# A change to a kernel

A Trainium2 kernel in raw Bass. Each change is traced through the code before it is run; then its result is given, and at the end why.

## The inputs

From the reference program:

~~~python
kernel_name = 'mk_adj_preln_d2_adj_r2_26a72e'
_drawn_inputs = setup_inputs
def setup_inputs(seed: int=0):
    np.random.seed(seed)
    _w = jnp.asarray
    def _rec_inputs():
        import jax
        import jax.numpy as jnp
        _gk = jax.random.key(seed)
        x = -0.000929 + 1 * jax.random.normal(jax.random.fold_in(_gk, 1), (8192, 128), jnp.float32)
        _a = jax.random.bernoulli(jax.random.fold_in(_gk, 2), 0.00195312, (8192, 8192))
        _a = jnp.logical_or(_a, jnp.swapaxes(_a, -1, -2))
        _a = jnp.logical_or(_a, jnp.eye(8192, dtype=bool))
        adj = _a.astype(jnp.int32)
        return (x, adj)
    x, adj = _rec_inputs()
    def _L0_gnn_setup():
        import jax, jax.numpy as jnp
        import numpy as np
        N = 4096
        IN = 128
        OUT = 128
        THR = 0.0001
        ALPHA = 0.2
        NEG = -1000000000.0
        key = jax.random.key(seed)
        k1, k2, k3, k4 = jax.random.split(key, 4)
        inp = jax.random.normal(k1, (N, IN), jnp.float32)
        W = jax.random.normal(k2, (IN, OUT), jnp.float32) * (1.414 * np.sqrt(2.0 / (IN + OUT)))
        a = jax.random.normal(k3, (2 * OUT, 1), jnp.float32) * (1.414 * np.sqrt(2.0 / (2 * OUT + 1)))
        adj = jax.random.randint(k4, (N, N), 0, 2, jnp.int32)
        return {'input': inp, 'W': W, 'a': a, 'adj': adj, 'M': N}
    _L0_gnn_all = _L0_gnn_setup()
    _L0_gnn_in = {k: v for k, v in _L0_gnn_all.items() if k in ('W', 'a')}
    del _L0_gnn_all
    def _L1_gnn_setup():
        import jax, jax.numpy as jnp
        import numpy as np
        ALPHA = 0.2
        NEG_INF = -9000000000000000.0
        key = jax.random.key(seed)
        k1, k2, k3, k4 = jax.random.split(key, 4)
        N, F_IN, F_OUT = (4096, 128, 128)
        h = jax.random.normal(k1, (N, F_IN), dtype=jnp.float32)
        adj = jax.random.randint(k2, (N, N), 0, 2, dtype=jnp.int32)
        W = jax.random.normal(k3, (F_IN, F_OUT), dtype=jnp.float32) * (1.414 / np.sqrt(F_IN))
        a = jax.random.normal(k4, (2 * F_OUT, 1), dtype=jnp.float32) * (1.414 / np.sqrt(2 * F_OUT))
        return {'h': h, 'adj': adj, 'W': W, 'a': a}
    _L1_gnn_all = _L1_gnn_setup()
    _L1_gnn_in = {k: v for k, v in _L1_gnn_all.items() if k in ('W', 'a')}
    del _L1_gnn_all
    return {'x': x, 'adj': adj, 'L0_gnn_W': _L0_gnn_in['W'], 'L0_gnn_a': _L0_gnn_in['a'], 'L1_gnn_W': _L1_gnn_in['W'], 'L1_gnn_a': _L1_gnn_in['a']}
def setup_inputs(seed=0):
    import zlib
    import numpy as np
    out = dict(_drawn_inputs(seed))
    spreads = {}
    factors = {'L1_gnn_a': 8.0}
    for name, (base, spread) in spreads.items():
        noise = np.random.default_rng([zlib.crc32(name.encode()), seed]).standard_normal(out[name].shape)
        drawn = base * np.exp(spread * noise) if base else spread * noise
        out[name] = jnp.asarray(drawn.astype(out[name].dtype))
    for name, factor in factors.items():
        out[name] = (out[name] * factor).astype(out[name].dtype)
    return out
~~~

## The kernel

This version passes the check below. Parts that the changes do not touch are left out, as marked.

~~~python
from contextlib import ExitStack
import concourse.bass as bass
from concourse import mybir
ALU = mybir.AluOpType
ACT = mybir.ActivationFunctionType
AX = mybir.AxisListType
F32 = mybir.dt.float32
BF16 = mybir.dt.bfloat16
U8 = mybir.dt.uint8
U16 = mybir.dt.uint16
I32 = mybir.dt.int32
N = 8192
F = 128
P = 128
T = N // P
FZ = F + 1
HZ = F + 3
ALPHA = 0.2
# ... lines 19 to 25 left out
ACCS = 3
# ... lines 27 to 30 left out
QT = T // Q
QN = QT * P
XP = 8
XQ = 4
UN = 6
LEAD = 4
LOOPS = (T - LEAD) // UN
G = 8
GW = G * P
NG = T // G
BK = 4
HALVES = 2
COLS = 2
LC = N // BK // COLS
CT = T // COLS
SBT = 8
# ... lines 47 to 54 stand in the diff
FOLDS = 8
CB = CH // P
STEEP = 200.0
FAST_SPREAD = 85.0
SHIFT = 30.0
# ... lines 60 to 62 left out
def kernel_program(nc, x, adj, W0, a0, W1, a1, out):
    ctx = ExitStack()
    def sb(name, shape, dt=F32):
        return ctx.enter_context(nc.sbuf_tensor(name, shape, dt))
# ... lines 67 to 69 left out
    def sem(name):
        if name not in sems:
            sems[name] = ctx.enter_context(nc.semaphore(name))
        return sems[name]
    with ctx:
# ... lines 75 to 78 left out
        r_row = part(N, N)
# ... lines 80 to 83 left out
        h_all = sb("h_all", [P, T, HZ])
# ... lines 85 to 95 left out
        mean, var, std, rstd, tmp, invalid = [sb(nm, [P, T]) for nm in
# ... lines 97 to 112 left out
        rho_col = sb("rho_col", [P, T])
        r_col = sb("r_col", [P, T])
        low_exp = sb("low_exp", [P, 2])
        at_risk = sb("at_risk", [P, T])
        path = sb("path", [P, 1], I32)
        lin = sb("lin", [P, T])
# ... lines 119 to 125 stand in the diff
        v_part = sb("v_part", [P, NC])
        v_top = sb("v_top", [P, 4])
# ... lines 128 to 131 left out
        scale = sb("scale", [P, UN])
# ... lines 133 to 142 left out
        turn = [bank(0, 2), bank(2, 2)]
        acc = [bank(4 + i) for i in range(ACCS)]
        spare = bank(7)
        x_mid = nc.dram_tensor("x_mid", [N, F], F32, kind="Internal").ap()
        h_mid = nc.dram_tensor("h_mid", [N, F], F32, kind="Internal").ap()
# ... lines 148 to 154 stand in the diff
        edges = part(2 * N, ER * SBT * GW // 4)
        edge_words = edges.rearrange("p (s b h i) -> p s h b i", s=ER, b=SBT, h=HALVES)
        edge_bytes = edges.bitcast(U8).rearrange("p (s b n k) -> p s b k n", s=ER, b=SBT, k=BK)
        edge_blocks = edges.bitcast(U8).rearrange("p (s w) -> p s w", s=ER)
        adj_in = [part(4 * N - (NA - i) * LC, LC).bitcast(I32) for i in range(NA)]
        assert 2 * N + ER * SBT * GW // 4 <= 4 * N - NA * LC
# ... lines 161 to 167 stand in the diff
        index_made = sem(p + "index_made")
        set_up = sem(p + "vector_set_up")
        x_loaded = [sem(p + f"x_loaded{i}") for i in range(XP)]
# ... lines 171 to 181 left out
        h_kept = [sem(p + f"h_kept{i}") for i in range(2)]
# ... lines 183 to 192 left out
        diag_ready = sem(p + "diag_ready")
        r_spread = sem(p + "r_spread")
        r_turned = sem(p + "r_turned")
        rows_ready = sem(p + "rows_ready")
        r_stored = sem(p + "r_stored")
        r_loaded = sem(p + "r_loaded")
        mean_ready = sem(p + "mean_ready")
        mean_done = sem(p + "mean_done")
        risk_ready = sem(p + "risk_ready")
# ... lines 202 to 208 stand in the diff
        quartered = sem(p + "counts_quartered")
        counted = sem(p + "counted")
# ... lines 211 to 217 stand in the diff
        x_stored = sem(p + "x_stored")
        out_stored = sem(p + "out_stored")
        x_all = part(N, N).rearrange("p (t f) -> p t f", f=F)
        at = 4 * N
        wTs = [part(at + i * GW, GW) for i in range(RING)]
        at += RING * GW
        xr, hr, yy, ye = [part(at + i * GW, GW) for i in range(4)]
        at += 4 * GW
        assert at <= 5 * N
        zTs = [yy, ye]
# ... lines 228 to 233 stand in the diff
            return ap.rearrange("p (t f) -> p t f", t=G)
        def eight_of(ap, i):
            return ap.rearrange("(g p t) f -> g p t f", g=NG, p=P)[i]
        def quarters(ap, i):
            c, t = divmod(i * TP, CT)
            four = ap.rearrange("(c b t j) f -> c b j t f", c=COLS, b=BK, j=BP)
            return [(slice(b * BP, (b + 1) * BP), four[c, b, :, t:t + TP, :]) for b in range(BK)]
        def part_of(layer, i):
            return slice(i * TP, (i + 1) * TP)
# ... lines 243 to 249 left out
        r_ps = bank(4, 2)
# ... lines 251 to 254 left out
        def acc_tile(g, k):
            b = bank(g % 2 * (G // 2) + k // 2)
            return b[:, k % 2 * 256:k % 2 * 256 + FZ]
        def sums_of(g):
            four = bank(g % 2 * (G // 2), G // 2).rearrange("p (k c) -> p k c", c=256)
# ... lines 260 to 267 stand in the diff
            r = n % PIECES
            h, k, a = r // (BK * BK), r // BK % BK, r % BK
            return g, c, h, k, a
        def load_piece(pool, n):
# ... lines 272 to 274 left out
            column = ((g * G + 2 * k + h) * BK + a) * COLS + c
# ... lines 276 to 278 left out
        def mask_piece(act, n):
            g, c, h, k, a = piece(n)
            act.wait_ge(adj_in_loaded[n % NA], 16 * (n // NA + 1))
            if n >= PIECES and k == 0 and a == 0:
                act.wait_ge(turned, turn_number(n // PIECES - 1, h, SUBS - 1))
            into = cnt[g % 2][:, a, 2 * k + h, c:c + 1] if n < NG * COLS * PIECES else None
            nc.scalar.activation(pack_bytes[h][:, k, a], adj_in[n % NA], ACT.Sigmoid, bias=half_step[:, 0:1], scale=STEEP,
# ... lines 286 to 300 stand in the diff
            steps = [0]
            def step(ins):
# ... lines 303 to 305 left out
            def indices(c, t0, t1):
                for b in range(BK):
                    q = slice(b * BP, (b + 1) * BP)
# ... lines 309 to 317 left out
            indices(0, 0, G)
            pool.wait_ge(x_loaded[XP // 2 - 1], 16 * BK)
            for n in range(len(PASSES) * PIECES):
                load_piece(pool, n)
                if n == 2:
                    pool.wait_ge(x_loaded[XP - 1], 16 * BK)
# ... lines 324 to 344 stand in the diff
                for q, block in quarters(x, g):
                    sp.dma_start(tiles(xr)[q], block).then_inc(xr_loaded, 16)
# ... lines 347 to 415 stand in the diff
            def deviation(layer, no, c):
                act.wait_ge(var_ready[layer], no + 1)
# ... lines 418 to 427 left out
            def keep_h(i):
                if i < NG - 1:
                    act.wait_ge(x_stored, 16 * (i + 1))
                for half in range(2):
# ... lines 432 to 435 left out
                    into = tiles(ye)[:, half * TP // 2:(half + 1) * TP // 2, :] if i < NG - 1 \
                        else h_all[:, half_of(i, half), 0:F]
                    nc.scalar.activation(into, ps[:, :, 0:F], ACT.Identity).then_inc(h_kept[1], 1)
            def elu(g):
                act.wait_ge(acc_read, g + 1)
                if g >= 1:
                    act.wait_ge(h1_stored, 16 * g)
# ... lines 443 to 448 stand in the diff
                nc.scalar.activation(r_col[:], lin[:], ACT.Exp, scale=ALPHA - 1.0).then_inc(r_ready, 1)
                nc.scalar.activation(D_col[:], d, ACT.Exp, scale=ALPHA, bias=exp_bias[:, 0:1])
# ... lines 451 to 459 stand in the diff
                if i == 6:
                    deviation(0, 1, slice(T // 2, T))
                if i in zT_at:
                    keep_first_zT(zT_at[i])
                if i == PIECES - 2:
                    exps(0)
# ... lines 466 to 471 stand in the diff
                        keep_zT(s // COLS - 2)
                    mask_piece(act, s * PIECES + i)
                    if s % COLS == 0 and s >= 4 and i == PIECES - 1:
                        keep_h(s // COLS - 2)
                    if s % COLS == 1 and s >= 3 and i == BK * BK:
                        elu((s - 3) // COLS)
            elu(NG - 1)
            deviation(1, NG - 1, part_of(1, NG - 1))
# ... lines 480 to 484 left out
        def tensor_fast(pe):
            def join_counts(g):
                pe.wait_ge(quartered, g + 1)
                for a in range(BK):
                    last = nc.tensor.matmul(counts_at(g), rows_of[:, a, :], quarter_counts[:, a, :],
                                            start=False, stop=(a == BK - 1), skip_group_check=True)
                last.then_inc(counted, 1)
# ... lines 492 to 501 left out
            def turn_z(layer, i):
# ... lines 503 to 506 left out
                for t in range(TP):
                    last = nc.tensor.transpose(zT_ps(layer, i)[:, t * P:(t + 1) * P], z[:, t, :], ident[:])
                last.then_inc(z_turned[layer], 1)
            def products(layer, i):
                zT = zTs[i % 2] if layer == 0 else yy
                pe.wait_ge(zT_ready[layer], i + 1)
                for half in range(2):
                    if layer == 0 and i >= 1:
                        pe.wait_ge(h_kept[0], 2 * i - 1 + half)
                    for t in range(TP // 2):
                        b = half * TP // 2 + t
                        last = nc.tensor.matmul(h_ps(layer, i, half)[:, t, :], zT[:, b * P:(b + 1) * P],
                                                W_exts[layer][:, 0:HZ], start=True, stop=True)
                    last.then_inc(h_done[layer], 1)
            def spread(layer):
# ... lines 522 to 527 left out
                for i in range(2):
                    c = slice(i * 512, (i + 1) * 512)
                    last = nc.tensor.matmul(r_ps[:, c], ones[:], r_diag[:, c], start=True, stop=True)
                last.then_inc(r_spread, 1)
                nc.tensor.transpose(rT_ps[0:T, 0:P], r_col[:], ident[:]).then_inc(r_turned, 1)
            def sum_tiles(layer, g):
                for j in range(T):
                    m = (layer * NG + g) * T + j
                    if j == 0 and layer * NG + g >= 2:
                        pe.wait_ge(acc_read, layer * NG + g - 1)
                        pe.wait_ge(h_kept[1], 2 * (g - 1) if layer == 0 else 2 * NG)
                    if g == 0 and j % (T // FOLDS) == 0:
                        pe.wait_ge(h_folded, layer * FOLDS + j // (T // FOLDS) + 1)
                    pe.wait_ge(formed, m + 1)
                    for k in range(G):
                        last = nc.tensor.matmul(acc_tile(g, k), wTs[m % RING][:, k * P:(k + 1) * P], h_all[:, j, 0:FZ],
                                                start=(j == 0 and k % 2 == 0), stop=(j == T - 1), skip_group_check=True)
                    last.then_inc(summed, 1)
# ... lines 546 to 579 left out
        def vector_fast(dve):
# ... lines 581 to 589 left out
            def statistics(source, i):
                for t in range(TP):
                    last = nc.vector.bn_stats(st[:, i * TP + t, :], source[:, t, :])
# ... lines 593 to 609 left out
            def normalise(layer, i, source, into, t0=0, t1=TP):
                for t in range(t0, t1):
                    b = i * TP + t
                    last = nc.vector.tensor_scalar(into[:, t, :], source[:, t, :], mean[:, b:b + 1],
                                                   rstd[:, b:b + 1], ALU.subtract, ALU.mult)
                if t1 == TP:
                    last.then_inc(z_ready[layer], 1)
            def x_part(i):
                return x_all[:, part_of(0, i), :]
            def first_statistics(i):
                dve.wait_ge(x_loaded[i], 16 * BK)
# ... lines 621 to 626 left out
            def keep_h(i):
                for half in range(2):
                    dve.wait_ge(h_done[0], 2 * i + half + 1)
                    nc.vector.tensor_copy(h_all[:, half_of(i, half), :], h_ps(0, i, half)).then_inc(h_kept[0], 1)
            def extreme_values(layer):
                sd = sds[layer]
                d = sd[:, :, 1]
                if layer == 0:
                    dve.wait_ge(h_kept[0], 2 * XP)
# ... lines 636 to 645 left out
                nc.vector.tensor_reduce(extremes[:, 2:3], invalid[:], AX.X, ALU.max).then_inc(extremes_ready, 1)
# ... lines 647 to 651 left out
                nc.vector.tensor_copy(top[:], spread_ps[:, P:P + 1])
                nc.vector.tensor_copy(flag[:, 1:2], spread_ps[:, P + 2:P + 3])
# ... lines 654 to 666 stand in the diff
                if layer == 1:
                    dve.wait_ge(r_stored, 16)
                nc.vector.tensor_copy(r_rows[0:T, :], rT_ps[0:T, 0:P]).then_inc(rows_ready, 1)
            def judge(layer):
                link(nc.vector.tensor_tensor(flag[:, 2:3], top[:], low[:], ALU.subtract))
# ... lines 672 to 674 left out
                else:
# ... lines 676 to 678 left out
                    link(nc.vector.tensor_scalar(flag[:, 1:2], risk_ps[:, 0:1], 0.0, None, ALU.is_gt))
                    link(nc.vector.tensor_tensor(verdict[:], verdict[:], flag[:, 1:2], ALU.max))
# ... lines 681 to 688 stand in the diff
                nc.vector.tensor_tensor(h_all[:, c, 0:F], h_all[:, c, 0:F], D[:, c].to_broadcast([P, T // FOLDS, F]),
                                        ALU.mult).then_inc(h_folded, 1)
            def scales(g):
                mine = slice(g * G, (g + 1) * G)
                nc.vector.tensor_scalar(fl[:], r_col[:, mine], low_exp[:, 1:2], low_exp[:, 0:1], ALU.max, ALU.mult)
                dve.wait_ge(summed, (g + 1) * T)
                link(nc.vector.tensor_scalar(inv[:], sums_of(g), SMALL, None, ALU.max))
                nc.vector.scalar_tensor_tensor(at_risk[:, mine], sums_of(g), THR * 1.001, fl[:], ALU.mult, ALU.is_gt)
# ... lines 697 to 703 stand in the diff
                cols = slice(k * F, (k + 1) * F)
                return nc.vector.scalar_tensor_tensor(yy[:, cols], acc_tile(g, k)[:, 0:F], inv[:, k:k + 1],
                                                      hr[:, cols], ALU.mult, ALU.add)
            def finish_0(g, step):
                if step == 0:
                    scales(g)
                elif step == 1:
                    for k in range(G // 2):
                        scaled(g, k)
                elif step == 2:
                    for k in range(G // 2, G):
                        last = scaled(g, k)
                    last.then_inc(acc_read, 1)
# ... lines 717 to 719 left out
                elif step == 4:
                    dve.wait_ge(xr_loaded, 16 * BK * (g + 1))
                    nc.vector.tensor_tensor(ye, ye, xr, ALU.add).then_inc(out_ready, 1)
# ... lines 723 to 732 left out
            def finish_1(g):
# ... lines 734 to 737 left out
                dve.wait_ge(res_loaded, (g + 1) * 16)
                for k in range(G):
                    cols = slice(k * F, (k + 1) * F)
                    last = nc.vector.scalar_tensor_tensor(xr[:, cols], mean_row[:], fl[:, k:k + 1], xr[:, cols],
                                                          ALU.mult, ALU.add)
                link(last)
                if g >= 1:
                    dve.wait_ge(out_stored, g * 16 * BK)
                for k in range(G):
                    cols = slice(k * F, (k + 1) * F)
                    last = nc.vector.scalar_tensor_tensor(xo[:, cols], acc_tile(g, k)[:, 0:F], inv[:, k:k + 1],
                                                          xr[:, cols], ALU.mult, ALU.add)
                last.then_inc(acc_read, 1)
# ... lines 751 to 783 stand in the diff
            nc.vector.memset(a_threes[1][:, 2:3], 1.0)
            nc.vector.memset(ones[:], 1.0).then_inc(set_up, 1)
            link(nc.vector.memset(rows_of[:], 0.0))
            dve.wait_ge(ident_made, 2)
            link(nc.vector.tensor_reduce(one_each[:], ident[:].rearrange("p (b i) -> p i b", b=BK), AX.X, ALU.add))
            for a in range(BK):
                nc.vector.tensor_copy(rows_of[:, a, a * BP:(a + 1) * BP], one_each[:])
            keep_WT(0)
            for i in range(XP // 2):
                last = first_statistics(i)
# ... lines 794 to 828 left out
            dve.wait_ge(exps_ready, 1)
            fold(0, 0)
# ... lines 831 to 838 stand in the diff
                        keep_rows(0)
                    if g == 0 and j == 2:
                        judge(0)
                    if g == 0 and j in turn_late:
# ... lines 843 to 851 stand in the diff
            for step in range(9):
                finish_0(NG - 1, step)
# ... lines 854 to 857 left out
            dve.wait_ge(h_kept[1], 2 * NG)
            fold(1, 0)
# ... lines 860 to 866 stand in the diff
                        keep_rows(1)
                    if g == 0 and j == 2:
                        nc.vector.tensor_reduce(flag[:, 0:1], at_risk[:], AX.X, ALU.max).then_inc(risk_ready, 1)
                        link(nc.vector.tensor_reduce(z_sum_all, z_sums[:], AX.X, ALU.add))
                        nc.vector.tensor_scalar(mean_cols, ones[:], z_sum_all, 1.0 / N, ALU.mult, ALU.mult)\
                            .then_inc(mean_ready, 1)
                    if g == 0 and j == 12:
                        dve.wait_ge(mean_done, 1)
                        nc.vector.tensor_copy(mean_row[:], mean_ps[:, 0:F])
# ... lines 876 to 883 stand in the diff
            with nc.Block() as block:
# ... lines 885 to 899 left out
        def general_prepare(layer, x_in, W_in, a_in):
            first = layer == 0
            x_all = weights[0].rearrange("p (t f) -> p t f", f=F)
            hn = weights[1].rearrange("p (t f) -> p t f", f=F)
            at = 4 * N
# ... lines 905 to 908 left out
            mean, var, std, rstd, tmp, d_valid, invalid = [part(at + i * T, T) for i in range(7)]
# ... lines 910 to 931 left out
            def wait(eng, sm, per_layer, value):
                eng.wait_ge(sm, layer * per_layer + value)
            x_loaded = [sem(n + f"x_loaded{i}") for i in range(XQ)]
# ... lines 935 to 946 left out
            h_kept = sem(n + "h_kept")
# ... lines 948 to 959 left out
            def sync_rows(sp):
# ... lines 961 to 963 left out
                for i in range(XQ):
                    c = slice(i * TQ, (i + 1) * TQ)
                    sp.dma_start(x_all[:, c, :], x_view[:, c, :]).then_inc(x_loaded[i], 16)
                if first:
                    for q in range(Q):
                        wait(sp, h_kept, 2 * Q, 2 * (q + 1))
# ... lines 970 to 976 left out
            def vector_rows(dve):
# ... lines 978 to 982 left out
                def variance(i):
                    wait(dve, x_loaded[i], 16, 16)
                    c = slice(i * TQ, (i + 1) * TQ)
                    for t in range(i * TQ, (i + 1) * TQ):
                        last = nc.vector.bn_stats(st[:, t, :], x_all[:, t, :])
# ... lines 988 to 1005 left out
                def normalise(q):
                    for t in range(q * QT, (q + 1) * QT):
                        last = nc.vector.tensor_scalar(hn[:, t, :], x_all[:, t, :], mean[:, t:t + 1],
                                                       rstd[:, t:t + 1], ALU.subtract, ALU.mult)
                    last.then_inc(hn_ready, 1)
# ... lines 1011 to 1021 left out
                wait(dve, h_kept, 2 * Q, 2 * Q)
# ... lines 1023 to 1030 left out
                nc.vector.tensor_reduce(extremes[:, 2:3], invalid, AX.X, ALU.max).then_inc(extremes_ready, 1)
# ... lines 1032 to 1050 left out
            def scalar_rows(act):
# ... lines 1052 to 1055 left out
                def keep(q):
                    tiles = slice(q * QT, (q + 1) * QT)
                    wait(act, h_done, Q, q + 1)
                    nc.scalar.activation(h_all[:, tiles, 0:F], h_ps[q % 2][:, :, 0:F], ACT.Identity)\
                        .then_inc(h_kept, 1)
                    nc.scalar.activation(sd_col[:, tiles, :], h_ps[q % 2][:, :, F:F + 3], ACT.Identity)\
                        .then_inc(h_kept, 1)
# ... lines 1063 to 1072 left out
            def tensor_rows(pe):
                def turn_hn(q):
# ... lines 1075 to 1077 left out
                    for i in range(QT):
                        last = nc.tensor.transpose(hn_ps[q % 2][:, i * P:(i + 1) * P], hn[:, q * QT + i, :], ident[:])
                    last.then_inc(hn_turned, 1)
                def products(q):
                    wait(pe, hnT_ready, Q, q + 1)
                    if q >= 2:
                        wait(pe, h_kept, 2 * Q, 2 * (q - 1))
                    for i in range(QT):
                        last = nc.tensor.matmul(h_ps[q % 2][:, i, :], hnT[q % 2][:, i * P:(i + 1) * P],
                                                W_ext, start=True, stop=True)
                    last.then_inc(h_done, 1)
# ... lines 1089 to 1112 left out
        def general_path(layer, x_in, x_to):
            first = layer == 0
# ... lines 1115 to 1128 left out
            turned = sem(n + "unit_turned")
            by_act = sem(n + "wT_by_act")
            summed = sem(n + "unit_summed")
            acc_read = sem(n + "acc_read")
# ... lines 1133 to 1135 left out
            res_loaded = [sem(n + f"res_loaded{i}") for i in range(ACCS)]
# ... lines 1137 to 1148 left out
            def chunk(c):
# ... lines 1150 to 1158 left out
            def wait(eng, sm, it, per_step, value):
                if value > 0:
                    eng.wait_ge(sm, it * (UN * per_step) + value)
            def runs(st, lag):
                return 0 <= st - lag < T
            def wait_adj(eng, it, st, i):
                no = st * LK + i
                eng.wait_ge(adj_loaded[no % ADJS], it * (UN * LK // ADJS * 16) + (no // ADJS + 1) * 16)
            def wait_slot(eng, it, st, c):
                wait(eng, turned, it, U, (st - SLOTS) * U + (c + 1) * UC if st >= SLOTS else 0)
            def wait_moved(eng, it, st, u):
                if u < 0:
                    st, u = st - 1, u + U
                wait(eng, by_act, it, U, (st - 1) * U + u + 1 if st >= 1 else 0)
            def sync_rows(sp):
                def step(it, st):
                    for i in range(LK):
# ... lines 1176 to 1184 left out
                        if i == 3 and runs(st, 1):
                            b = (st - 1) % ACCS
                            wait(sp, out_ready, it, 1, st - ACCS)
                            sp.dma_start(x_res[:, b], x_view[it * UN + (st - 1)]).then_inc(res_loaded[b], 16)
                            if first:
                                sp.dma_start(h_res[:, b], h_view[it * UN + (st - 1)]).then_inc(res_loaded[b], 16)
                sp.dma_start(d_row, d_mid.partition_broadcast(P)).then_inc(d_loaded, 16)
                if first:
                    sp.dma_start(h_all[:, :, 0:F], h_mid.rearrange("(t p) f -> p t f", p=P)).then_inc(h_restored, 16)
# ... lines 1194 to 1196 left out
            def scalar_rows(act):
                def move_unit(it, st, u):
                    if runs(st, 1):
                        wait(act, turned, it, U, (st - 1) * U + u + 1)
# ... lines 1201 to 1203 left out
                def step(it, st):
                    for c in range(NC):
                        for u in range(c * UC, (c + 1) * UC):
                            move_unit(it, st, u)
                        if first and c == 1 and runs(st, 2):
                            wait(act, acc_read, it, 1, st - 1)
                            wait(act, rest_link, it, 2, (st - 3) * 2 + 1)
                            nc.scalar.activation(y_exp[:], y[:], ACT.Relu, scale=-1.0).then_inc(y_neg_ready, 1)
                            wait(act, y_neg_ready, it, 1, st - 1)
                            nc.scalar.activation(y_exp[:], y_exp[:], ACT.Exp, scale=-1.0).then_inc(y_exp_ready, 1)
# ... lines 1214 to 1221 left out
            def tensor_rows(pe):
                def turn_unit(it, st, u):
# ... lines 1224 to 1230 left out
                    for b in range(UJ):
                        j = (u * UJ + b) * P
                        last = nc.tensor.transpose(turn[u % 2][:, b * P:(b + 1) * P],
                                                   weights[(st - 1) % SLOTS][:, j:j + P], ident[:])
                    last.then_inc(turned, 1)
                def sum_unit(it, st, u):
                    wait_moved(pe, it, st, u)
                    if u == 0:
                        wait(pe, acc_read, it, 1, st - ACCS)
                    for b in range(UJ):
                        j = u * UJ + b
                        last = nc.tensor.matmul(acc[(st - 1) % ACCS][:, 0:F], wT[u % 2][:, b * P:(b + 1) * P],
# ... lines 1243 to 1442 left out
~~~

## The check

Each version is built for the chip and then run in the instruction-level simulator with its race detector on. The run must end, and the outputs must be finite and agree with the reference within bounds. A version can fail by a data race, a semaphore race, a deadlock, NaN or inf, wrong values, a read of memory that it has not written, or a refusal by the build. The simulator fills memory that was never written with NaN and refuses most reads of bytes that still belong to an earlier tile.

## Change 1, to the kernel above

~~~diff
--- before.py
+++ after.py
@@ -47,8 +47,9 @@
 SUBS = CT // SBT
 NSUB = T // SBT
 PIECES = HALVES * BK * BK
-KEPT = [0, 1]
-PASSES = list(range(NG * COLS)) + [c for c in range(NG * COLS) if c not in KEPT]
+ORDER = [3, 0, 1, 2, 4, 5, 6, 7]
+KEPT = COLS * ORDER[0]
+PASSES = list(range(NG * COLS)) + [KEPT + 1] + [COLS * g + c for g in ORDER[1:] for c in range(COLS)]
 NA = 6
 ER = 5
 RING = 4
@@ -119,7 +120,7 @@
         top = sb("top", [P, 1])
         low = sb("low", [P, 1])
         base = sb("base", [P, 1])
-        exp_bias = sb("exp_bias", [P, 2])
+        exp_bias = sb("exp_bias", [P, 3])
         flag = sb("flag", [P, 3])
         z_part = sb("z_part", [P, SLOTS, NC])
         cnt_part = sb("cnt_part", [P, SLOTS, NC])
@@ -148,7 +149,7 @@
         r_mid = nc.dram_tensor("r_mid", [1, N], F32, kind="Internal").ap()
         h1_mid = nc.dram_tensor("h1_mid", [NG - 1, P, GW], F32, kind="Internal").ap()
         d_mid = nc.dram_tensor("d_mid", [1, N], F32, kind="Internal").ap()
-        edgesT = nc.dram_tensor("edgesT", [NG * NSUB, P, SBT * GW], U8, kind="Internal").ap()
+        edgesT = nc.dram_tensor("edgesT", [SUBS, P, SBT * GW], U8, kind="Internal").ap()
         packs = [part(h * CT * P, CT * P) for h in range(HALVES)]
         pack_bytes = [w.bitcast(U8).rearrange("p (a w k) -> p k a w", a=BK, k=BK) for w in packs]
         pack_words = [w.rearrange("p (a m j) -> p m a j", a=BK, j=BP) for w in packs]
@@ -161,7 +162,7 @@
         adj_in_loaded = [sem(f"adj_in_loaded{i}") for i in range(NA)]
         masked = sem("masked")
         turned = sem("edges_turned")
-        edges_stored = [sem(f"edges_stored{i}") for i in range(ER)]
+        edges_stored = sem("edges_stored")
         adj_pieces = adj.rearrange("r (w n) -> (r w) n", n=LC)
         p = "p_"
         ident_made = sem(p + "ident_made")
@@ -202,7 +203,7 @@
         risk_spread = sem(p + "risk_spread")
         chain = sem(p + "vector_chain")
         links = [0]
-        edges_loaded = [sem(p + f"edges_loaded{i}") for i in range(ER)]
+        edges_loaded = sem(p + "edges_loaded")
         h_folded = sem(p + "h_folded")
         formed = sem(p + "formed")
         summed = sem(p + "summed")
@@ -211,7 +212,7 @@
         acc_read = sem(p + "acc_read")
         y_neg_ready = sem(p + "y_neg_ready")
         y_exp_ready = sem(p + "y_exp_ready")
-        hr_loaded = sem(p + "hr_loaded")
+        hr_ready = sem(p + "hr_ready")
         xr_loaded = sem(p + "xr_loaded")
         res_loaded = sem(p + "res_loaded")
         out_ready = sem(p + "out_ready")
@@ -228,6 +229,7 @@
         r_diag = hr
         xo = hr
         sds = [sd_col, sd_next]
+        D_inv = invalid
         mean_cols = hr[:, 0:P]
         TP = T // XP
         def tiles(ap):
@@ -260,8 +262,9 @@
             return four[:, :, F]
         def counts_at(g):
             return bank(g % 2 * (G // 2))[:, 160:160 + G]
-        def r_of(g):
-            r = r_ps if g == 0 else r_row[:, g * GW:(g + 1) * GW]
+        def r_of(layer, g):
+            row = g if layer == 0 else ORDER[g]
+            r = r_ps if g == 0 else r_row[:, row * GW:(row + 1) * GW]
             return r.rearrange("p (k n) -> p k n", k=BK)
         def piece(n):
             g, c = divmod(PASSES[n // PIECES], COLS)
@@ -286,15 +289,17 @@
                                  accum_out=into).then_inc(masked, 1)
         def turn_number(turn, h, s):
             return turn * HALVES * SUBS + h * SUBS + s + 1
-        def stores_into(slot, below):
-            return len([b for b in range(slot, below, ER) if b // SUBS in KEPT])
+        def place(turn, s):
+            return (turn if turn < NG * COLS else turn + 1) * SUBS + s
+        def slot(place):
+            return place % ER
         def turn_edges(dve, turn, h, s):
-            block = PASSES[turn] * SUBS + s
+            at = place(turn, s)
             if s == 0:
                 dve.wait_ge(masked, turn * PIECES + (h + 1) * BK * BK)
-            if turn < NG * COLS and h == 0 and stores_into(block % ER, block) > 0:
-                dve.wait_ge(edges_stored[block % ER], 16 * stores_into(block % ER, block))
-            nc.vector.transpose(edge_words[:, block % ER, h],
+            if at // SUBS in (KEPT + 1, KEPT + 2):
+                dve.wait_ge(edges_stored, 16 * SUBS)
+            nc.vector.transpose(edge_words[:, slot(at), h],
                                 pack_words[h][:, s * SBT:(s + 1) * SBT])\
                 .then_inc(turned, 1)
         def pool_fast(pool):
@@ -324,21 +329,24 @@
                 if n == PIECES + PIECES // 2:
                     indices(0, G, CT)
                     indices(1, 0, CT)
+        def load_x(eng, i, which):
+            for q, block in quarters(x, i)[2 * which:2 * which + 2]:
+                eng.dma_start(x_all[q, part_of(0, i), :], block).then_inc(x_loaded[i], 16)
         def sync_fast(sp):
             def load_weights(layer, W_in, a_in):
                 sp.dma_start(W_exts[layer][:, 0:F], W_in).then_inc(w_loaded[layer], 16)
                 sp.dma_start(a_threes[layer][:, 0:1], a_in[0:F, :]).then_inc(w_loaded[layer], 16)
                 sp.dma_start(a_threes[layer][:, 1:2], a_in[F:2 * F, :]).then_inc(w_loaded[layer], 16)
-            def store_block(block):
-                sp.wait_ge(turned, turn_number(block // SUBS, HALVES - 1, block % SUBS))
-                sp.dma_start(edgesT[block], edge_blocks[:, block % ER]).then_inc(edges_stored[block % ER], 16)
+            def store_kept(s):
+                sp.wait_ge(turned, turn_number(KEPT, HALVES - 1, s))
+                sp.dma_start(edgesT[s], edge_blocks[:, slot(place(KEPT, s))]).then_inc(edges_stored, 16)
+            def load_kept(s):
+                at = NG * NSUB + s
+                sp.wait_ge(formed, (at - ER + 1) * SBT)
+                sp.dma_start(edge_blocks[:, slot(at)], edgesT[s]).then_inc(edges_loaded, 16)
             def store_x(g):
                 sp.wait_ge(out_ready, g + 1)
                 sp.dma_start(eight_of(x_mid, g), tiles(ye)).then_inc(x_stored, 16)
-            def load_hr(g):
-                if g >= 1:
-                    sp.wait_ge(acc_read, g)
-                sp.dma_start(tiles(hr), eight_of(h_mid, g)).then_inc(hr_loaded, 16)
             def load_xr(g):
                 if g >= 1:
                     sp.wait_ge(z_turned[1], g)
@@ -347,69 +355,55 @@
             def store_h1(i):
                 sp.wait_ge(h_kept[1], 2 * (i + 1))
                 sp.dma_start(h1_mid[i], ye).then_inc(h1_stored, 16)
-            def rows(layer):
+            def store_r(layer):
                 sp.wait_ge(rows_ready, layer + 1)
                 sp.dma_start(r_mid.rearrange("o (t p) -> (o t) p", p=P), r_rows[0:T, :]).then_inc(r_stored, 16)
                 sp.wait_ge(r_stored, 16 * (layer + 1))
-                sp.dma_start(r_row[:, GW:N], r_mid[:, GW:N].partition_broadcast(P)).then_inc(r_loaded, 16)
+            def load_r(c):
+                sp.dma_start(r_row[:, c], r_mid[:, c].partition_broadcast(P)).then_inc(r_loaded, 16)
             load_weights(0, W0, a0)
             for i in range(XP):
-                for q, block in quarters(x, i):
-                    sp.dma_start(x_all[q, part_of(0, i), :], block).then_inc(x_loaded[i], 16)
+                load_x(sp, i, 0)
                 if i == 3:
                     load_weights(1, W1, a1)
-            for i in range(XP):
-                sp.wait_ge(h_kept[0], 2 * (i + 1))
-                sp.dma_start(eight_of(h_mid, i), h_all[:, part_of(0, i), 0:F]).then_inc(x_loaded[i], 16)
-            store_block(0)
-            rows(0)
-            for block in range(1, SUBS):
-                store_block(block)
-            for i in range(XP):
-                sp.wait_ge(x_loaded[i], 16 * BK + 16)
-            load_hr(0)
+            store_r(0)
+            load_r(slice(GW, 3 * GW))
             load_xr(0)
-            for block in range(SUBS, 2 * SUBS):
-                store_block(block)
+            sp.wait_ge(formed, T // 2)
+            load_r(slice(3 * GW, N))
             for g in range(1, NG):
-                load_hr(g)
                 store_x(g - 1)
                 load_xr(g)
                 store_h1(g - 1)
-            def load_edges(block):
-                if block // SUBS not in KEPT:
-                    return
-                if block >= ER:
-                    sp.wait_ge(formed, NG * T + (block - ER + 1) * SBT)
-                sp.dma_start(edge_blocks[:, block % ER], edgesT[block]).then_inc(edges_loaded[block % ER], 16)
+                if g == KEPT // COLS - 1:
+                    for s in range(SUBS):
+                        store_kept(s)
             def store_out(g):
                 sp.wait_ge(acc_read, NG + g + 1)
-                for q, block in quarters(out, g):
+                for q, block in quarters(out, ORDER[g]):
                     sp.dma_start(block, tiles(xo)[q]).then_inc(out_stored, 16)
             def load_residual(g):
                 if g >= 1:
                     sp.wait_ge(acc_read, NG + g)
-                sp.dma_start(tiles(xr), eight_of(x_mid, g)).then_inc(res_loaded, 16)
+                sp.dma_start(tiles(xr), eight_of(x_mid, ORDER[g])).then_inc(res_loaded, 16)
+            sp.wait_ge(edges_stored, 16 * SUBS)
+            for s in range(SUBS):
+                load_kept(s)
             sp.wait_ge(h1_stored, 16 * (NG - 1))
+            sp.wait_ge(hr_ready, NG)
             sp.wait_ge(summed, NG * T)
             for i in range(NG - 1):
                 sp.dma_start(h_all[:, part_of(1, i), 0:F], h1_mid[i].rearrange("p (t f) -> p t f", f=F))\
                     .then_inc(h1_loaded, 16)
-            for i in range(ER):
-                sp.wait_ge(edges_stored[i], 16 * stores_into(i, NG * NSUB))
-            sp.wait_ge(formed, NG * T)
-            for block in range(ER):
-                load_edges(block)
             store_x(NG - 1)
-            rows(1)
+            store_r(1)
+            load_r(slice(0, N))
             sp.wait_ge(x_stored, 16 * NG)
             sp.wait_ge(z_turned[1], NG)
-            load_residual(0)
-            for block in range(ER, NG * NSUB):
-                load_edges(block)
-                if block % NSUB == NSUB - 1 and block // NSUB >= 1:
-                    store_out(block // NSUB - 1)
-                    load_residual(block // NSUB)
+            for g in range(NG):
+                load_residual(g)
+                if g >= 1:
+                    store_out(g - 1)
             store_out(NG - 1)
             sp.wait_ge(out_stored, 16 * BK * NG)
         def scalar_fast(act):
@@ -443,6 +437,15 @@
                 nc.scalar.activation(ye, yy, ACT.Relu, scale=-1.0).then_inc(y_neg_ready, 1)
                 act.wait_ge(y_neg_ready, g + 1)
                 nc.scalar.activation(ye, ye, ACT.Exp, scale=-1.0).then_inc(y_exp_ready, 1)
+            def make_hr(g):
+                act.wait_ge(h_folded, g + 1)
+                if g >= 1:
+                    act.wait_ge(acc_read, g)
+                for t in range(G):
+                    b = g * G + t
+                    last = nc.scalar.activation(tiles(hr)[:, t, :], h_all[:, b, 0:F], ACT.Identity,
+                                                scale=D_inv[:, b:b + 1])
+                last.then_inc(hr_ready, 1)
             def exps(layer):
                 d = sds[layer][:, :, 1]
                 act.wait_ge(lin_ready, layer + 1)
@@ -451,9 +454,12 @@
                 nc.scalar.activation(rho_col[:], d, ACT.Exp, scale=1.0 - ALPHA, bias=exp_bias[:, 1:2])\
                     .then_inc(exps_ready, 1)
                 if layer == 0:
+                    nc.scalar.activation(D_inv[:], d, ACT.Exp, scale=-ALPHA, bias=exp_bias[:, 2:3])
                     nc.scalar.activation(low_exp[:, 0:1], low[:], ACT.Exp, scale=ALPHA, bias=exp_bias[:, 0:1])
                     nc.scalar.activation(low_exp[:, 1:2], low[:], ACT.Exp, scale=1.0 - ALPHA, bias=exp_bias[:, 1:2])
             zT_at = {3: 0, 4: 1, 7: 2, 8: 3}
+            for i in range(XP):
+                load_x(act, i, 1)
             act.wait_ge(set_up, 1)
             deviation(0, 0, slice(0, T // 2))
             for i in range(PIECES):
@@ -466,6 +472,8 @@
                 mask_piece(act, i)
             for s in range(1, NG * COLS + 1):
                 for i in range(PIECES):
+                    if s % COLS == 0 and i == 8:
+                        make_hr(s // COLS - 1)
                     if s % COLS == 0 and s >= 4 and i == 18:
                         deviation(1, s // COLS - 2, part_of(1, s // COLS - 2))
                     if s % COLS == 0 and s >= 4 and i == 29:
@@ -654,13 +662,16 @@
                 link(nc.vector.tensor_scalar(low[:], spread_ps[:, P + 1:P + 2], -1.0, None, ALU.mult))
                 nc.vector.tensor_scalar(exp_bias[:, 0:1], top[:], -ALPHA, SHIFT, ALU.mult, ALU.add)
                 nc.vector.tensor_scalar(exp_bias[:, 1:2], top[:], ALPHA - 1.0, None, ALU.mult)
+                if layer == 0:
+                    nc.vector.tensor_scalar(exp_bias[:, 2:3], top[:], ALPHA, -SHIFT, ALU.mult, ALU.add)
                 nc.vector.tensor_scalar(lin[:], sd[:, :, 0], top[:, 0:1], 0.0, ALU.add, ALU.max)\
                     .then_inc(lin_ready, 1)
             def diagonals(layer):
+                first = 0 if layer == 0 else ORDER[0]
                 dve.wait_ge(r_ready, layer + 1)
                 nc.vector.tensor_tensor(r_diag.rearrange("p (t m) -> p t m", m=P),
                                         ident[:].rearrange("p (o m) -> p o m", o=1).to_broadcast([P, G, P]),
-                                        r_col[:, 0:G].rearrange("p (t o) -> p t o", o=1).to_broadcast([P, G, P]),
+                                        r_col[:, first * G:(first + 1) * G].rearrange("p (t o) -> p t o", o=1).to_broadcast([P, G, P]),
                                         ALU.mult).then_inc(diag_ready, 1)
             def keep_rows(layer):
                 dve.wait_ge(r_turned, layer + 1)
@@ -681,8 +692,6 @@
                     nc.vector.tensor_copy(path[:], verdict[:])
             def fold(layer, i):
                 D = D_col[:].rearrange("p (t o) -> p t o", o=1)
-                if layer == 0:
-                    dve.wait_ge(x_loaded[i], 16 * BK + 16)
                 if i == 0:
                     nc.vector.tensor_copy(h_all[:, :, F:FZ], D)
                 c = slice(i * T // FOLDS, (i + 1) * T // FOLDS)
@@ -697,7 +706,7 @@
                 link(nc.vector.reciprocal(inv[:], inv[:]))
                 dve.wait_ge(counted, g + 1)
                 link(nc.vector.tensor_tensor(inv[:], inv[:], counts_at(g), ALU.mult))
-                dve.wait_ge(hr_loaded, 16 * (g + 1))
+                dve.wait_ge(hr_ready, g + 1)
                 if g >= 1:
                     dve.wait_ge(h_done[1], 2 * g)
             def scaled(g, k):
@@ -751,33 +760,32 @@
             def form_tiles(layer, g, between):
                 for j in range(T):
                     m = (layer * NG + g) * T + j
-                    block = (g * T + j) // SBT
-                    if j % SBT == 0:
-                        if layer == 0:
-                            dve.wait_ge(turned, turn_number(block // SUBS, HALVES - 1, block % SUBS))
-                        elif block // SUBS in KEPT:
-                            dve.wait_ge(edges_loaded[block % ER], 16 * stores_into(block % ER, block + 1))
+                    if m % SBT == 0:
+                        if m // CT == NG * COLS:
+                            dve.wait_ge(edges_loaded, 16 * SUBS)
                         else:
-                            dve.wait_ge(turned, turn_number(turn_of[block // SUBS], HALVES - 1, block % SUBS))
+                            turn = m // CT if layer == 0 else m // CT - 1
+                            dve.wait_ge(turned, turn_number(turn, HALVES - 1, m // SBT % SUBS))
                     if m >= RING:
                         dve.wait_ge(summed, m - RING + 1)
-                    nc.vector.scalar_tensor_tensor(wTs[m % RING].rearrange("p (k n) -> p k n", k=BK), r_of(g),
-                                                   rho_col[:, j:j + 1], edge_bytes[:, block % ER, j % SBT],
+                    nc.vector.scalar_tensor_tensor(wTs[m % RING].rearrange("p (k n) -> p k n", k=BK), r_of(layer, g),
+                                                   rho_col[:, j:j + 1], edge_bytes[:, slot(m // SBT), j % SBT],
                                                    ALU.max, ALU.mult).then_inc(formed, 1)
                     between(j)
             def fold_next(layer, g, j):
                 if g == 0 and j % (T // FOLDS) == 0 and j < T - T // FOLDS:
                     fold(layer, j // (T // FOLDS) + 1)
-            def turn_next(layer, turn, j):
-                if j % CT in turn_at:
+            def turn_next(layer, g, j):
+                chunk = (layer * NG + g) * COLS + j // CT + 1
+                turn = chunk if layer == 0 else chunk - 1
+                if j % CT in turn_at and chunk != NG * COLS and turn < len(PASSES):
                     h, s = turn_at[j % CT]
-                    block = PASSES[turn] * SUBS + s
-                    if layer * NG * NSUB + block >= ER:
-                        dve.wait_ge(formed, (layer * NG * NSUB + block - ER + 1) * SBT)
+                    at = place(turn, s)
+                    if at >= ER:
+                        dve.wait_ge(formed, (at - ER + 1) * SBT)
                     turn_edges(dve, turn, h, s)
             turn_at = {15: (0, 0), 17: (0, 1), 19: (0, 2), 24: (0, 3), 25: (1, 0), 27: (1, 1), 29: (1, 2), 31: (1, 3)}
             turn_late = {1: (1, 1), 3: (1, 2), 5: (1, 3)}
-            turn_of = {PASSES[i]: i for i in range(NG * COLS, len(PASSES))}
             finish_at = {5: 0, 7: 1, 9: 2, 34: 3, 36: 4, 37: 5, 44: 6, 45: 7, 46: 8}
             nc.vector.memset(half_step[:], -STEEP / 2)
             nc.vector.memset(a_threes[0][:, 2:3], 1.0)
@@ -831,8 +839,8 @@
             turn_edges(dve, 0, 1, 0)
             dve.wait_ge(r_spread, 1)
             for g in range(NG):
-                if g == 1:
-                    dve.wait_ge(r_loaded, 16)
+                if g in (1, 3):
+                    dve.wait_ge(r_loaded, 16 if g == 1 else 32)
                 def between(j):
                     fold_next(0, g, j)
                     if g == 0 and j == 0:
@@ -843,9 +851,7 @@
                         turn_edges(dve, 0, *turn_late[j])
                     if g >= 1 and j in finish_at:
                         finish_0(g - 1, finish_at[j])
-                    turn = g * COLS + j // CT + 1
-                    if turn < NG * COLS:
-                        turn_next(0, turn, j)
+                    turn_next(0, g, j)
                     if j == 38:
                         nc.vector.tensor_reduce(quarter_counts[:], cnt[g % 2][:], AX.X, ALU.add).then_inc(quartered, 1)
                 form_tiles(0, g, between)
@@ -860,7 +866,7 @@
             dve.wait_ge(r_spread, 2)
             for g in range(NG):
                 if g == 1:
-                    dve.wait_ge(r_loaded, 32)
+                    dve.wait_ge(r_loaded, 48)
                 def between(j):
                     fold_next(1, g, j)
                     if g == 0 and j == 0:
@@ -876,8 +882,7 @@
                         judge(1)
                     if g >= 1 and j == 3:
                         finish_1(g - 1)
-                    if g * COLS + j // CT + 1 in turn_of:
-                        turn_next(1, turn_of[g * COLS + j // CT + 1], j)
+                    turn_next(1, g, j)
                 form_tiles(1, g, between)
             finish_1(NG - 1)
         def fast_program():
~~~

### Trace

1. Hunks in order.
- Constants: `ORDER`, `KEPT = 6`, `PASSES` of 16 + 1 + 14 = 31 entries.
- `exp_bias` grows to [P, 3]; `edgesT` shrinks to 4 blocks.
- `edges_stored` and `edges_loaded` become single semaphores; `hr_loaded` becomes `hr_ready`; `D_inv` aliases `invalid`.
- `r_of` takes a layer; `place`, `slot` and `turn_edges` are renumbered.
- x loads are split between the SP and Activation queues.
- SP: `store_kept`, `load_kept`, `r_row` loaded in two pieces in layer 0, `load_hr` and `h_mid` stores removed, outputs and residuals indexed by `ORDER`.
- ACT: `make_hr`, `D_inv` in `exps(0)`.
- Vector: third bias, `diagonals`, `fold` without its wait, `hr_ready`, `form_tiles`, `turn_next`, `r_loaded` waits of 16, 32 and 48.

2. Numbering. T = 64, G = 8, NG = 8, CT = 32, SUBS = 4, NSUB = 8, PIECES = 32. Layer 1 walks column groups 3, 0, 1, 2, 4, and so on. Chunk 16 is PASSES value 6, reloaded; chunk 17 is turn 16, `PASSES[16] = 7`; chunk 31 is turn 30, the last entry. `form_tiles` uses `m // CT - 1` and `turn_next` uses `chunk - 1`, so the two agree, and `turn < len(PASSES)` stops chunk 32. Numbering is consistent. The ACT loop over turns 17 to 30 is left out (lines 480 to 484).

3. Is a kept block overwritten before it is stored? Chunk 6 has places 24..27, slots 4, 0, 1, 2. Places 29, 30, 31 and 32 reuse those slots; they lie in chunks 7 and 8, which wait `edges_stored, 16 * SUBS` = 64, the full total of four stores. No partial total is awaited, so sharing the semaphore is harmless here.

4. Can that wait deadlock? Vector needs the stores at (g=3, j=15). SP reaches `store_kept` at g = 2 after `store_x(1)`, `load_xr(2)`, `store_h1(1)`. The last needs `h_kept[1] >= 4`, from `keep_h(1)` at ACT s=6, i=31. Vector's own wait on `masked` for turn 7 already lies behind that call in ACT order, so `keep_h(1)` does not depend on the blocked Vector instruction. The stores need turn 6, finished at (g=2, j=63). There is no cycle.

5. Reload: `at` = 64..67 waits `formed` 480, 488, 496, 504, all layer 0. Each is the end of the previous tenant of its slot (place 59..62). Vector at m = 512 waits `edges_loaded` 64, the whole sum. SP waits `edges_stored` 64 before reading DRAM. Chunk 17 starts at place 68, slot 3, waiting formed 512, the end of place 63. Closed.

6. `make_hr(g)` runs at s = 2(g+1), i = 8, for s = 2..16, eight calls. It waits `h_folded >= g+1`; fold g covers tiles 8g..8g+7, exactly those read. It waits `acc_read >= g`, after the last reader of the old hr; Vector increments that at (g, j=9). Vector needs `hr_ready` g+1 at (g+1, j=5). ACT can reach its point once turn 2g+1, h=0 is turned at (g, j=24). No deadlock.

7. hr shares bytes with `r_diag`. Is PE's read over before `make_hr(0)`? Vector turns (1,1..3) of turn 0 at g=0, j=1, 3, 5, after `dve.wait_ge(r_spread, 1)`; ACT s=1, i=16 waits for turned 8. Thus r_spread precedes it.

8. `D_inv` has no increment of its own, and ACT reads it later as a scale. `exps(0)` is called at i = 30 of pass 0; later mask instructions increment `masked`, `turn_edges(dve, 0, 1, 0)` waits for 32, and ACT waits on the resulting `turned` before s=1, i=16. The round trip orders the write before `make_hr(0)` at s=2. Value: D is exp(ALPHA·d − ALPHA·top + SHIFT), D_inv the exact negated exponent, so folded h times D_inv restores h. The bias is written before `lin_ready`. Uses of `invalid` in layer 1 within lines 636 to 645 follow the printed `finish_0(NG - 1, step)`, which waits `hr_ready` 8; other hidden uses cannot be seen.

9. h_all later: SP adds `sp.wait_ge(hr_ready, NG)` before the h1 loads, and `keep_h(7)` depends on products that follow `finish_0(7)`. Both writes come after the reads. x loads from two queues add to 64 on `x_loaded[i]`, and every visible wait asks for all 64, so mixing the queues is safe.

10. `r_loaded`, first trips. SP issues `load_r(slice(GW, 3 * GW))`, which adds 16, then `load_xr(0)`, then `sp.wait_ge(formed, T // 2)`, then `load_r(slice(3 * GW, N))`, which adds another 16 to the same semaphore. Vector at g = 1 waits for 16, at g = 3 for 32. Is the first load known to have finished when the second is issued? SP waits on no `r_loaded` value between them. `formed` 32 comes from Vector in g = 0, which reads `r_ps` and has not waited on `r_loaded`; `load_xr(0)` gives no completion either. Nothing orders them.

11. Consequence. The Trainium skill's DMA page says a DMA's 16 is the sum of its engines' separate increments, that completion is not FIFO per issuing engine, and that two DMAs in flight on one semaphore can meet a lower wait with the later one's increments. So Vector's wait for 16 can be met, for example, by 10 from the first and 6 from the second, while part of columns GW..3GW is missing. At g = 1 the STT reads `r_row[:, GW:2*GW]` behind only that wait. Issuing on one queue does not repair this.

12. Is the `formed` wait a practical guard? It gives the first load about 32 tiles of time, so values may well be right on a timed run, yet it is no happens-before edge. The removed code had one r load per layer, and layer 1's followed Vector's first wait, so it never awaited a partial total over two r loads in flight together.

13. Remaining: in layer 1 the single `load_r(slice(0, N))` raises to 48, after Vector passed 32 at g = 3, so that wait is sound. `diagonals` takes tiles 24..31 for g = 0, matching `ORDER[0] = 3`; `load_residual` and `store_out` use `ORDER[g]` alike, with `acc_read` guarding xr and xo. `res_loaded` is one load at a time.

14. Weighing. Slots, kept blocks and `make_hr` close on printed waits; the riskiest buffer reuse, hr, closes on `act.wait_ge(acc_read, g)`. What stays open is `r_loaded >= 16` at g = 1, which increments of two unordered DMAs can meet. The forecast is a report of a semaphore race, met there first; a pass remains possible if the detector takes DMAs of one queue as ordered.

Verdict before the run: it fails with a semaphore race (chance of passing: 30 in 100).

### Result

The version failed with a semaphore race.

~~~text
SemaphoreRace: DVE (I-12644) waits for semaphore $155 p_r_loaded >= 16, which can be met by SP (I-77) (incremented it to 16) and also by SP (I-83) (incremented it to 32): on hardware the wait may pass after either.
~~~

## Trying a fix

Trace step 10 found this: I-77 is `load_r(slice(GW, 3 * GW))`, I-83 is `load_r(slice(3 * GW, N))`, and DVE's I-12644 is the g = 1 wait for 16. SP must see `r_loaded` reach 16 before issuing the second load.

~~~diff
--- before.py
+++ after.py
@@ -371,4 +371,5 @@
             load_xr(0)
             sp.wait_ge(formed, T // 2)
+            sp.wait_ge(r_loaded, 16)
             load_r(slice(3 * GW, N))
             for g in range(1, NG):
~~~

At the new wait only the first load can have added to `r_loaded`, so 16 means that it has landed, and the second load's 16 follows it. The waits for 32 and 48 keep their totals. SP waits for a DMA it has already issued, so no cycle arises. The remaining risk is a second fault hidden behind the first, in the left-out uses of `invalid`, `finish_1` or the last ACT loop; a pass is likely. Chance of passing: 82 in 100.

The patched version passed the check.

The run confirms that one SP wait removes the reported race and that no second fault shows in the simulator; the patched version was not run on a chip. It cures the fault: the second load's increments now follow the first load's full 16. Both row loads, their places and the shared semaphore remain. Given up is only the freedom to have the two loads in flight together. The wait in SP is one way and not the only one: a semaphore of its own for the second load, with the later totals adjusted, would also have removed the race. The printed lines show no further place to mend.

## Why change 1 failed

The deciding rule rests on the Trainium skill's DMA page, as step 11 has it: two DMAs in flight together can meet a lower wait with increments of both. The lower total therefore proves the first DMA's data only if the later DMA's increments are ordered after the first DMA's full 16, or after the wait itself. By that page a chip can be harmed too; the head start of under 32 tiles makes this rare, likely, but orders nothing. Before the change each layer had one load, and layer 1's followed `sp.wait_ge(summed, NG * T)`, hence Vector's first wait.

The trace in hindsight. Steps 10 and 11 decided it, and both hold. Step 12 was right not to take the `formed` wait for a guard.

The patched version keeps the kept-block stores and reload, `make_hr`, `D_inv` and the split x loads, so in the simulator those closings hold; nothing about a chip follows from that. The wait for 48, which step 13 found sound, stayed as it was and drew no report.

Step 2 noted the left-out loop over turns 17 to 30. Step 8 left hidden uses of `invalid` open, and step 9's dependence of `keep_h(7)` on products rests partly on left-out lines. The passing run showed no fault from any of them.

To carry over. When one DMA load is split into two on a semaphore that is awaited at the first load's total, check that the second is issued only after the first has completed or after the wait for the first load's total has passed, or that each load has its own semaphore. A wait on another engine's progress counts only if that progress lies behind that completion or that wait.
